# A change to a kernel

A Trainium2 kernel in raw Bass. Each change is traced through the code before it is run; then its result is given, and at the end why.

## The inputs

The reference program's inputs, by name, type and shape:

~~~text
x: float32 [3125, 128]
src: int32 [100000]
dst: int32 [100000]
L0_gnn_Wl0: float32 [128, 256]
L0_gnn_bl0: float32 [256]
L0_gnn_Wr0: float32 [128, 256]
L0_gnn_Wl1: float32 [256, 128]
L0_gnn_bl1: float32 [128]
L0_gnn_Wr1: float32 [256, 128]
L0_gnn_scale0: float32 []
L0_gnn_scale1: float32 []
L1_gnn_in_W: float32 [128, 128]
L1_gnn_in_b: float32 [128]
L1_gnn_dn_W: float32 [3, 128, 128]
L1_gnn_dn_b: float32 [3, 128]
L1_gnn_dn_g: float32 [3, 128]
L1_gnn_dn_beta: float32 [3, 128]
L1_gnn_pool_w: float32 [3, 128]
L1_gnn_bot_W: float32 [128, 128]
L1_gnn_bot_b: float32 [128]
L1_gnn_up_W: float32 [3, 256, 128]
L1_gnn_up_b: float32 [3, 128]
L1_gnn_up_g: float32 [3, 128]
L1_gnn_up_beta: float32 [3, 128]
L1_gnn_out_W: float32 [128, 128]
L1_gnn_out_b: float32 [128]
~~~

## The kernel

This version passes the check below. Parts that the changes do not touch are left out, as marked.

~~~python
from contextlib import ExitStack
import concourse.bass as bass
from concourse import mybir
ALU = mybir.AluOpType
ACT = mybir.ActivationFunctionType
AX = mybir.AxisListType
F32 = mybir.dt.float32
F16 = mybir.dt.float16
BF16 = mybir.dt.bfloat16
FP8 = mybir.dt.float8e4
I32 = mybir.dt.int32
U32 = mybir.dt.uint32
P = 128
NODES, FEAT, EDGES = 3125, 128, 100000
TILES = -(-NODES // P)
TAIL = NODES - (TILES - 1) * P
PAD = TILES * P
BLOCKS = 7
BLOCK = 448
COLS = BLOCKS * BLOCK
assert NODES <= COLS <= PAD
WIN = 8
# ... lines 23 to 35 left out
BATCH_PAIRS = BATCH // 2
# ... lines 37 to 40 left out
BLOCK_BATCHES = BLOCK // (BATCH * WIN)
FIRST_SUMS = 4
# ... lines 43 to 45 left out
CHECK_LAG = 4
FITS = 7
EP, EC = 125, 800
DMA = 16
# ... lines 50 to 65 left out
PACKINGS = 2
LEVEL_TILES = tuple(-(-n // P) for n in LAYOUT_NODES)
PITCH = (PAD,) + tuple(n + P for n in LAYOUT_NODES[1:])
COL_BLOCKS = (tuple((b * BLOCK, BLOCK) for b in range(BLOCKS)), ((0, 391), (391, 391), (782, 390), (1172, 390))) + (((0, 391), (391, 390)),) * 2
PASSES = (((0, 4), (4, 6), (6, BLOCKS)), ((0, 2), (2, 3), (3, 4)), ((0, 1), (1, 2)), ((0, 1), (1, 2)))
X_PARTS = ((4 * P, HALF, NODES), (3 * P, 8 * P, LEVEL_NODES[1]), (2 * P, LEVEL_NODES[2]))
MOST_DEGREE_ROOT = 20.0
assert MOST_DEGREE_ROOT ** 2 > SLOTS + 1
# ... lines 74 to 79 stand in the diff
    return [(t, min(3, tiles - t)) for t in range(0, tiles, 3)]
def gather_groups(level):
    return fours(LEVEL_TILES[level + 1])
def store_groups(level):
    return {13: [(0, 5), (5, 4), (9, 4)], 7: [(0, 4), (4, 3)]}[LEVEL_TILES[level + 1]]
def half_units(level):
    units = []
    for g, (m0, n) in enumerate(store_groups(level)):
# ... lines 88 to 99 left out
def before(counts, i):
    return sum(counts[:i])
# ... lines 102 to 111 left out
WHOLE_STEPS = (4096, 256, 16, 1)
INDEX_STEPS = WHOLE_STEPS[1:]
def score_keys(level):
    return [(2 * level + half, WHOLE_STEPS) for half in range(2)]
def tie_keys(level):
    return [k for lv in range(level - 1, -1, -1) for k in score_keys(lv)] + [(6, INDEX_STEPS)]
def gnn_kernel(nc, a, out):
    with ExitStack() as ctx:
        def sb(name, shape, dt):
            return ctx.enter_context(nc.sbuf_tensor(name, shape, dt))
        def sem(name):
            return ctx.enter_context(nc.semaphore(name))
        def dram(name, shape, dt):
            return nc.dram_tensor(name, shape, dt, kind="Internal").ap()
        edges = dram("edges", (EDGES,), I32)
        edge_table = dram("edge_table", (ROWS, SLOTS), I32)
        dk_dram = dram("dk_dram", (4, 2 * TILES, P), F32)
# ... lines 129 to 135 stand in the diff
        region1, region2 = region12[:, 0:6400], region12[:, 6400:12800]
        region34 = sb("region34", [P, 12800], F32)
        parts, region3 = region34[:, 0:6400], region34[:, 6400:12800]
# ... lines 139 to 151 left out
        slot_parts = sb("slot_parts", [P, 2, TILES], I32)
# ... lines 153 to 156 left out
        node_of = sb("node_of", [P, 3, LEVEL_TILES[1]], U32)
        d_up = sb("d_up", [P, PACKINGS, LEVEL_TILES[1]], F32)
# ... lines 159 to 172 left out
        keys = sb("keys", [P, 7, TILES], F32)
# ... lines 174 to 179 left out
        block_stats = keys[:, 0:2, :].rearrange("p k t -> p (k t)")[:, 0:6 * BLOCKS].rearrange("p (b k) -> p b k", k=6)
        flag = sb("flag", [P, 1], I32)
        tie = sb("tie", [P, 1], I32)
# ... lines 183 to 185 left out
        words = adj[:, :].bitcast(F32)
        gen_cols = words[:, 0:COLS]
        gen_hot = words[:, 3200:3200 + COLS // 2].bitcast(BF16)
        gen_rows = words[:, 4800:5056].bitcast(F16)
        gen_kept = words[:, 5100:8300].bitcast(F16).rearrange("p (t c) -> p t c", t=TILES)
        gen_degrees = words[:, 8300:8300 + PAD]
        gen_src = words[:, 11500:11501].bitcast(I32)
        gen_spare = words[:, 11504:11505]
        gen_all_src, gen_all_dst = (words[:, 12000 + EC * k:12000 + EC * (k + 1)].bitcast(I32) for k in range(2))
        gen_dst_f = words[:, 11502:11503]
        gen_nodes = words[:, 11510:11510 + TILES]
# ... lines 197 to 220 left out
        new_squares = region3[:, 5008:5008 + 3 * BLOCK].rearrange("p (r n) -> p r n", r=3)
# ... lines 222 to 230 left out
        dst_in, src_in, packed = (region1[0:EP, EC * k:EC * (k + 1)].bitcast(I32) for k in range(3))
        last_window, last_f = region1[0:EP, 3456:3456 + LASTS].bitcast(I32), region1[0:EP, 3488:3488 + LASTS]
# ... lines 233 to 235 left out
        edge_rows = region2[:, 3200:3200 + GROUPS * SLOTS].bitcast(I32).rearrange("p (g s) -> p g s", g=GROUPS)
# ... lines 237 to 244 left out
        excess_junk = region3[:, 5008:5008 + TILES * BATCH * WIN // 2].bitcast(FP8).rearrange("p (t n) -> p t n", t=TILES)
        adj_words = adj[:, :].bitcast(U32).rearrange("p (t n) -> p t n", t=TILES)
        def r34(at, words):
# ... lines 248 to 262 stand in the diff
        level_agg = {("in", 0): agg_t, ("dn", 0): agg_t, ("dn", 1): r34(1664, 1562), ("dn", 2): r34(3100, 781), ("bot", 3): r34(2100, 781),
                     ("up", 2): r34(3100, 781), ("up", 1): r34(1664, 1562), ("up", 0): r34(1664, COLS), ("out", 0): agg_t}
        level_squares = {("dn", 0): squares, ("dn", 1): r34(3354, 1562), ("dn", 2): r34(3881, 781),
                         ("up", 2): r34(3881, 781), ("up", 1): r34(3354, 1562), ("up", 0): r34(4800, COLS)}
        level_parts = [r34(at, n * P).bitcast(F16).rearrange("p (t k f) -> p t k f", t=n, k=2) for at, n in zip((0, 0, 0, 1100), LEVEL_TILES)]
        level_d = [d_all, r34(6618, 1562), r34(6618, 781), r34(6618, 781)]
        level_diag = [None] + [r34(at, n * P).rearrange("p (t n) -> p t n", t=n) for at, n in ((8180, 13), (7400, 7), (7400, 7))]
        up_diag = r34(11100, 13 * P).rearrange("p (t n) -> p t n", t=13)
# ... lines 271 to 277 stand in the diff
        abs_in = r34(11200, P).rearrange("p (s f) -> p s f", s=1)
        abs_up = r34(11200, 2 * P).rearrange("p (s f) -> p s f", s=2)
        psum = ctx.enter_context(nc.psum_tensor("psum", [P, 8, 512], F32))
# ... lines 281 to 348 left out
        totals_in = sem("totals_in")
        totals_out = sem("totals_out")
        hw_ready = sem("hw_ready")
# ... lines 352 to 361 stand in the diff
        final_ready = sem("final_ready")
        final_turned = sem("final_turned")
        w2_ready = sem("w2_ready")
        stored = sem("stored")
        more_consts = sem("more_consts")
        adj_stored = sem("adj_stored")
        node_rows_out = sem("node_rows_out")
        keys_ready = sem("keys_ready")
        nodes_stored = sem("nodes_stored")
        tile_counted = sem("tile_counted")
        counts_out = sem("counts_out")
        ranks_ready = sem("ranks_ready")
        picks_ready = sem("picks_ready")
# ... lines 375 to 380 stand in the diff
        dve_turn_done = sem("dve_turn_done")
        act_turned = sem("act_turned")
        dve_turned = sem("dve_turned")
# ... lines 384 to 421 left out
        C_TILES = [LEVEL_TILES[c[1] + (c[0] == "up" and c[1] < PACKINGS)] for c in CONVS]
# ... lines 423 to 425 left out
        X_ENDS = [tuple(COL_BLOCKS[0][b1 - 1][0] + BLOCK for _, b1 in PASSES[0]) if c[0] == "in" else () if c[0] == "out"
# ... lines 427 to 430 left out
        ups = [i for i, c in enumerate(CONVS) if c[0] == "up" and c[1] < PACKINGS]
        ACT_TURNS, DVE_TURNS = ([turn_counts(lv)[e][1] for lv in range(PACKINGS)] for e in range(2))
# ... lines 433 to 435 left out
        SKIP_GROUPS = [len((threes if lv == 0 else fours)(LEVEL_TILES[lv])) for lv in range(PACKINGS)]
# ... lines 437 to 443 left out
        SRC_GATHERS = [[n for _, n in store_groups(lv)] + [0] * 3 for lv in range(PACKINGS)]
        ROW_GATHERS = [[len(range(2 * g, min(2 * g + 2, LEVEL_TILES[lv + 1]))) for g in range(7)] for lv in range(PACKINGS)]
        HALF_STORES = [[len(half_parts(lv)) * ((len(store_groups(lv)) + 1 - k) // 2) for k in range(2)] for lv in range(PACKINGS)]
        def x_arrived(i, t):
            return before(C_X, i) + 1 + sum(end <= t * P for end in X_ENDS[i][:-1])
        def src_arrived(level, g):
            return DMA * sum(SRC_GATHERS[lv][g] for lv in range(level + 1))
        def rows_arrived(turn, g):
            return DMA * sum(ROW_GATHERS[k][g] for k in range(turn + 1))
        def half_saved(level, g):
            return DMA * (before([h[g % 2] for h in HALF_STORES], level) + len(half_parts(level)) * (g // 2 + 1))
        def src_block(level, m):
            at, words = gathered_src[level]
            return region12[:, at + m * words:at + (m + 1) * words]
        def dst_block(level, n):
# ... lines 459 to 465 stand in the diff
            return LEVEL_TILES[level] * 2 * (b1 - b0)
        def half_rows(level, g):
            words = store_groups(level)[g][1] * P // 4
            return r34(half_at[level][g % 2], LEVEL_TILES[level] * words).rearrange("p (d w) -> p d w", w=words)
        def turn_unit(level, u):
# ... lines 471 to 473 left out
            if u < len(halves):
                g, d0, count, at, n = halves[u]
                to = half_rows(level, g).bitcast(FP8)[:, d0:d0 + count, at * P:(at + n) * P]
                return e, k, bank, to, psum[:, bank, 0:count * n * P].rearrange("p (d n) -> p d n", d=count)
            n, g = full_units(level)[u - len(halves)]
            m0, count = gather_groups(level)[g]
            to = packed_adj[level + 1][:, m0:m0 + count, n * P:(n + 1) * P]
            return e, k, bank, to, psum[:, bank, 0:count * P].rearrange("p (d n) -> p d n", d=count)
# ... lines 482 to 499 left out
        def _(sp):
# ... lines 501 to 514 left out
            def store_tiles(t0, t1):
                sp.dma_start(out[t0 * P:t1 * P, :].rearrange("(t p) f -> p t f", p=P),
                             nodebuf[:, t0 * P:t1 * P].rearrange("p (t f) -> p t f", f=FEAT)).then_inc(stored, DMA)
# ... lines 518 to 525 stand in the diff
                sp.dma_start(dk_dram[0], dk_rows).then_inc(dk_out, DMA)
                sp.wait_ge(dk_out, DMA)
                row = dk_dram[0].rearrange("(v t) p -> v (t p)", v=2)
                sp.wait_ge(proj_done, 2 * TILES)
                sp.wait_ge(blocks_out, BLOCKS * FIRST_UNIT)
                sp.dma_start(d_all, row[0:1, 0:COLS].broadcast_to((P, COLS))).then_inc(db_in, DMA)
# ... lines 532 to 538 stand in the diff
                            last = max(u for u, unit in enumerate(units) if unit[0] == g and unit[1] < d1) + 1
                            sp.wait_ge(act_turned, before(ACT_TURNS, lv) + (last + 1) // 2)
                            sp.wait_ge(dve_turned, before(DVE_TURNS, lv) + last // 2)
                            sp.dma_start(half_table[lv].rearrange("(d p) w -> p d w", p=P)[:, d0:d1, m0 * P // 4:(m0 + n) * P // 4],
                                         half_rows(lv, g).bitcast(I32)[:, d0:d1, :]).then_inc(half_stored[g % 2], DMA)
                    if lv < PACKINGS - 1:
                        sp.wait_ge(act_turned, before(ACT_TURNS, lv + 1))
                        sp.wait_ge(dve_turned, before(DVE_TURNS, lv + 1))
                        sp.dma_start(adj_table[lv + 1].rearrange("(t p) w -> p t w", p=P), packed_adj[lv + 1].bitcast(I32)).then_inc(adj_stored, DMA)
# ... lines 548 to 588 left out
        def _(pool):
# ... lines 590 to 604 left out
            for n, step in enumerate(WHOLE_STEPS):
                pool.iota(steps_iota[:, n, :], pattern=[[step, FAN]], base=-sum(WHOLE_STEPS[:n]), channel_multiplier=0,
                          allow_small_or_imprecise_dtypes=True).then_inc(consts_ready, 1)
            pool.iota(keys[:, 6, :], pattern=[[-P, TILES]], base=4095, channel_multiplier=-1,
# ... lines 609 to 627 left out
            with pool.If(general < 1):
                def gather(to, table, rows, signal):
                    pool.indirect_dma_start(out=to, out_offset=None, in_=table,
                                            in_offset=bass.IndirectOffsetOnAxis(ap=rows, axis=0)).then_inc(signal, DMA)
                pool.wait_ge(node_rows_out, L_RAW[0])
                for lv in range(PACKINGS):
# ... lines 634 to 645 stand in the diff
                        gather(dst_block(lv, n).bitcast(I32), half_table[lv], node_of[:, lv, n:n + 1], rows_gathered[n // 2])
                for t, signal in enumerate(UP_SIGNALS):
                    if t == 0:
# ... lines 649 to 653 left out
                    gather(up_block(0, t).bitcast(I32), adj_table[0], node_of[:, 0, t:t + 1], up_gathered[signal])
# ... lines 655 to 708 left out
        def _(dve):
            steps = [0]
            def step(ins):
                ins.then_inc(dve_step, 1)
                steps[0] += 1
                dve.wait_ge(dve_step, steps[0])
            def rsqrt(to, of, half):
                v = nc.vector
                step(v.tensor_scalar(half.bitcast(I32), of.bitcast(I32), 1, None, ALU.logical_shift_right))
                step(v.tensor_scalar(to.bitcast(I32), half.bitcast(I32), -1.0, RSQRT_MAGIC, ALU.mult, ALU.add))
                for _ in range(3):
                    step(v.tensor_tensor(half, to, to, ALU.mult))
                    step(v.scalar_tensor_tensor(half, half, -0.5, of, ALU.mult, ALU.mult))
                    step(v.scalar_tensor_tensor(to, half, 1.5, to, ALU.add, ALU.mult))
# ... lines 723 to 728 left out
            def layernorm(src, to, junk, n):
# ... lines 730 to 738 left out
                return nc.vector.scalar_tensor_tensor(tiles(to), tiles(src), 0.0, per_node(inv), ALU.max, ALU.mult)
            def fit_powers(c0, c1, psum_cols):
# ... lines 741 to 743 left out
                step(nc.vector.tensor_scalar(bits.bitcast(I32), bits.bitcast(I32), 0x7F800000, None, ALU.bitwise_and))
                step(nc.vector.tensor_scalar(f.bitcast(I32), bits.bitcast(I32), -1.0, float(268 << 23), ALU.mult, ALU.add))
                step(nc.vector.tensor_scalar(u.bitcast(I32), f.bitcast(I32), -1.0, float(254 + 3 << 23), ALU.mult, ALU.add))
# ... lines 747 to 786 left out
            def edge_keys(g):
                dve.wait_ge(gathered[g], DMA)
                low, high, dest = (work[k].bitcast(I32) for k in range(3))
# ... lines 790 to 838 left out
            def general_degrees(level):
# ... lines 840 to 843 left out
                for b in range(BLOCKS):
                    nc.vector.tensor_copy(gen_degrees[:, b * BLOCK:(b + 1) * BLOCK], psum[:, b, 0:BLOCK]).then_inc(gen_degrees_back, 1)
# ... lines 846 to 865 left out
            def first_agg(to):
                return lambda b: nc.vector.tensor_scalar(to[:, b * BLOCK:(b + 1) * BLOCK], psum[:, b, 0:BLOCK],
                                                         1.0 / (UNIT_SCALE * COUNT), None, ALU.mult)
            def project(layer, width, bias, factor, to):
                for t in range(TILES):
# ... lines 871 to 874 left out
                    nc.vector.scalar_tensor_tensor(to[:, t, :], psum[:, t % 4, 0:width], factor[:, t:t + 1], tmp,
# ... lines 876 to 894 left out
            step(nc.vector.tensor_scalar(magnitude.bitcast(I32), vecs[:].bitcast(I32), 0x7FFFFFFF, None, ALU.bitwise_and))
# ... lines 896 to 904 left out
            nc.vector.tensor_scalar(abs_w.bitcast(I32), weights[:].bitcast(I32), 0x7FFFFFFF, None, ALU.bitwise_and).then_inc(abs_ready, 1)
# ... lines 906 to 930 left out
            def tanh(to, x, p, x2):
# ... lines 932 to 938 left out
                step(v.tensor_scalar(to, x2, TANH_Q[0], None, ALU.mult))
                for c in TANH_Q[1:-1]:
                    step(v.scalar_tensor_tensor(to, to, c, x2, ALU.add, ALU.mult))
                step(v.tensor_scalar(to, to, TANH_Q[-1], None, ALU.add))
                step(v.reciprocal(x2, to))
                step(v.tensor_tensor(to, p, x2, ALU.mult))
                step(v.tensor_scalar(to, to, BELOW_1, -BELOW_1, ALU.min, ALU.max))
                step(v.tensor_scalar(p, x, TANH_CLAMP, 1.0 - BELOW_1, ALU.is_ge, ALU.mult))
                step(v.tensor_tensor(to, to, p, ALU.add))
                step(v.tensor_scalar(p, x, -TANH_CLAMP, 1.0 - BELOW_1, ALU.is_le, ALU.mult))
                step(v.tensor_tensor(to, to, p, ALU.subtract))
            def second_layer(norm1):
# ... lines 951 to 953 left out
                for b0, b1 in ((0, 4), (4, BLOCKS)):
                    blocks_of(2, b0, b1, first_agg(agg1t[:, 1, :]))
                    for b in range(b0, b1):
                        dve.wait_ge(sq_ready, 2 * BLOCKS + b + 1)
                        block = agg_squares[:, b * BLOCK:(b + 1) * BLOCK]
# ... lines 959 to 1004 left out
            def first_layer():
# ... lines 1006 to 1016 left out
                step(v.tensor_copy(total, psum[:, 7, BLOCK:BLOCK + TILES]))
# ... lines 1018 to 1053 left out
            def layers(by_edges):
# ... lines 1055 to 1115 left out
                def choose(level):
# ... lines 1117 to 1123 left out
                    sign, bits = p.bitcast(I32), th.bitcast(I32)
# ... lines 1125 to 1127 left out
                    step(v.tensor_scalar(keys[:, 2 * level, :], sign, 32769.0, None, ALU.add))
                    step(v.tensor_scalar(sign, bits, 0xFFFF, None, ALU.bitwise_and))
                    step(v.tensor_scalar(keys[:, 2 * level + 1, :], sign, 1.0, None, ALU.add))
# ... lines 1131 to 1135 left out
                    def narrow(which, steps, step, total):
                        step(v.tensor_tensor(key, keys[:, which, :], equal, ALU.mult))
                        skipped = len(WHOLE_STEPS) - len(steps)
                        step(v.memset(base, 1.0 + sum(WHOLE_STEPS[:skipped])))
                        for n, size in enumerate(steps):
                            step(v.scalar_tensor_tensor(
                                compare_buf, key.rearrange("p (o t) -> p o t", o=1).broadcast_to((P, FAN, TILES)), base,
                                steps_iota[:, skipped + n, :].rearrange("p (j o) -> p j o", o=1).broadcast_to((P, FAN, TILES)),
                                ALU.subtract, ALU.is_ge))
                            total(v.tensor_reduce(search[:, 16:16 + FAN], compare_buf, AX.X, ALU.add))
                            step(v.tensor_scalar(search[:, 48:48 + FAN], psum[:, 7, 0:FAN], need, 0.0, ALU.is_ge, ALU.add, accum_out=count))
                            step(v.scalar_tensor_tensor(base, count, float(size), base, ALU.mult, ALU.add))
                        step(v.tensor_scalar(base, base, -float(sum(WHOLE_STEPS)), None, ALU.add))
                        step(v.tensor_scalar(above, key, base, 0.0, ALU.is_gt, ALU.add, accum_out=search[:, 16:17]))
                        total(v.tensor_scalar(equal, key, base, 0.0, ALU.is_equal, ALU.add, accum_out=search[:, 17:18]))
                        step(v.tensor_tensor(chosen, chosen, above, ALU.add))
                        step(v.tensor_tensor(need, need, psum[:, 7, 0:1], ALU.subtract))
# ... lines 1153 to 1156 left out
                    for which, steps in score_keys(level):
                        narrow(which, steps, step, total)
# ... lines 1159 to 1161 left out
                    with dve.If(tied > 0):
                        tie_counts = [0, 0]
                        def tie_link(ins):
# ... lines 1165 to 1167 left out
                        def tie_total(ins):
# ... lines 1169 to 1171 left out
                        for which, steps in tie_keys(level):
                            narrow(which, steps, tie_link, tie_total)
# ... lines 1174 to 1177 left out
                for i, (kind, level, slot, slots, norm) in enumerate(CONVS):
# ... lines 1179 to 1182 left out
                    if i in UNSCALED:
                        step(v.tensor_reduce(bounds[:, slot:slot + 1], nodes_t, AX.X, ALU.max, apply_absolute_value=True))
                        v.tensor_scalar(abs_w.bitcast(I32), weights[:].bitcast(I32), 0x7FFFFFFF, None, ALU.bitwise_and).then_inc(abs_ready, 1)
# ... lines 1186 to 1205 left out
                    blocks_of(unit, 0, BLOCKS, lambda b: v.scalar_tensor_tensor(
                        agg_t[:, b * BLOCK:(b + 1) * BLOCK], psum[:, b, 0:BLOCK], unfit[:, i:i + 1], d_all[:, b * BLOCK:(b + 1) * BLOCK],
# ... lines 1208 to 1221 left out
                    else:
# ... lines 1223 to 1227 left out
                        for c0, c1 in halves(level):
                            if level == 0:
                                v.tensor_scalar(agg_t[:, c0:c1], agg_t[:, c0:c1], minus_mean, None, ALU.add).then_inc(v_centered, 1)
                            else:
                                v.scalar_tensor_tensor(agg_t[:, c0:c1], agg_t[:, c0:c1], minus_mean, kept[:, c0:c1],
                                                       ALU.add, ALU.mult).then_inc(v_centered, 1)
                        normed = sum(c[4] is not None for c in CONVS[:i]) + 1
# ... lines 1235 to 1239 left out
                        for h, (c0, c1) in enumerate(halves(level)):
                            dve.wait_ge(relu_done, 2 * normed - 1 + h)
# ... lines 1242 to 1255 left out
            def unet():
# ... lines 1257 to 1266 left out
                def turn(level):
                    for u in range(1, turns(level), 2):
                        e, k, bank, to, source = turn_unit(level, u)
# ... lines 1270 to 1275 left out
                        v.tensor_copy(to, source, saturate=False).then_inc(dve_turned, 1)
                def pick(level):
# ... lines 1278 to 1280 left out
                    at = search_at[level]
                    compare = r34(at, FAN * tiles_here).rearrange("p (j t) -> p j t", j=FAN)
                    at += FAN * tiles_here
                    equal, key, above, chosen = (r34(at + k * tiles_here, tiles_here) for k in range(4))
# ... lines 1285 to 1290 left out
                    else:
                        dve.wait_ge(node_rows_out, before(L_RAW, level + 1))
                        step(v.tensor_scalar(x, node_rows[level][:, :, P], pool_norm[:, level:level + 1], None, ALU.mult))
                    tanh(th, x, p, x2)
                    step(v.tensor_scalar(th, th, 0.0, None, ALU.add))
                    sign, bits = p.bitcast(I32), th.bitcast(I32)
                    key_hi, key_lo = (node_rows[level][:, :, P + k] for k in range(2))
# ... lines 1298 to 1302 left out
                    step(v.tensor_scalar(key_lo, sign, 1.0, None, ALU.add))
                    if level == 0:
                        v.tensor_copy(node_rows[0][:, :, P + 3], dcol[:, 0, 0, :])
# ... lines 1306 to 1312 stand in the diff
                    step(v.tensor_copy(equal, kept))
                    step(v.memset(chosen, 0.0))
                    step(v.memset(need, float(LEVEL_NODES[level + 1])))
                    def narrow(source, steps, step, total):
                        step(v.tensor_tensor(key, source, equal, ALU.mult))
                        skipped = len(WHOLE_STEPS) - len(steps)
                        step(v.memset(base, 1.0 + sum(WHOLE_STEPS[:skipped])))
                        for n, size in enumerate(steps):
                            step(v.scalar_tensor_tensor(
                                compare, key.rearrange("p (o t) -> p o t", o=1).broadcast_to((P, FAN, tiles_here)), base,
                                steps_iota[:, skipped + n, :].rearrange("p (j o) -> p j o", o=1).broadcast_to((P, FAN, tiles_here)),
                                ALU.subtract, ALU.is_ge))
                            total(v.tensor_reduce(search[:, 16:16 + FAN], compare, AX.X, ALU.add))
                            step(v.tensor_scalar(search[:, 48:48 + FAN], psum[:, 7, 0:FAN], need, 0.0, ALU.is_ge, ALU.add, accum_out=count))
                            step(v.scalar_tensor_tensor(base, count, float(size), base, ALU.mult, ALU.add))
                        step(v.tensor_scalar(base, base, -float(sum(WHOLE_STEPS)), None, ALU.add))
                        step(v.tensor_scalar(above, key, base, 0.0, ALU.is_gt, ALU.add, accum_out=search[:, 16:17]))
                        total(v.tensor_scalar(equal, key, base, 0.0, ALU.is_equal, ALU.add, accum_out=search[:, 17:18]))
                        step(v.tensor_tensor(chosen, chosen, above, ALU.add))
                        step(v.tensor_tensor(need, need, psum[:, 7, 0:1], ALU.subtract))
# ... lines 1333 to 1342 left out
                    narrow(key_hi, WHOLE_STEPS, step, total)
                    narrow(key_lo, WHOLE_STEPS, step, total)
# ... lines 1345 to 1347 left out
                    with dve.If(tied > 0):
                        tie_counts = [0, 0]
                        def tie_link(ins):
# ... lines 1351 to 1353 left out
                        def tie_total(ins):
                            ins.then_inc(tie_in[level], 1)
                            tie_counts[1] += 1
                            dve.wait_ge(tie_out[level], tie_counts[1])
# ... lines 1358 to 1364 stand in the diff
                    v.tensor_copy(kept16[:, 0:tiles_here], chosen).then_inc(kept_ready, 1)
                    dve.wait_ge(kept_ready, level + 2)
                    if level == PACKINGS:
# ... lines 1368 to 1378 left out
                    picks = r34(picks_at[level], pairs * P).bitcast(BF16).rearrange("p (t n i) -> p t n i", n=P, i=2)
# ... lines 1380 to 1391 left out
                    v.tensor_tensor(node_of[:, level, 0:packed_tiles], above_tiles, psum[:, 6, packed_tiles:2 * packed_tiles], ALU.add
# ... lines 1393 to 1400 left out
                for lv in range(1, PACKINGS + 1):
# ... lines 1402 to 1416 left out
                def fit_first():
                    v.tensor_scalar(abs_in.bitcast(I32), weights[:, in_slot:in_slot + 1, :].bitcast(I32), 0x7FFFFFFF, None, ALU.bitwise_and
# ... lines 1419 to 1423 left out
                for i, (kind, level, slot, slots, norm) in enumerate(CONVS):
                    n_tiles = LEVEL_TILES[level]
                    x, agg = level_x[level], level_agg[kind, level]
                    d_row = late_d if kind in ("up", "out") and level == 0 else level_d[level]
                    if i in POOLED:
                        pick(level - 1)
                        if level <= PACKINGS:
                            turn(level - 1)
                        packed_degrees(level)
                    if i == 5:
                        step(v.tensor_reduce(bounds[:, slot:slot + 1], level_x[3][:, 0:LAYOUT_NODES[3]], AX.X, ALU.max, apply_absolute_value=True))
                        v.tensor_scalar(abs_up.bitcast(I32), weights[:, slot:slot + 2, :].bitcast(I32), 0x7FFFFFFF, None, ALU.bitwise_and).then_inc(abs_ready, 1)
# ... lines 1436 to 1439 left out
                    d_src = d_up[:, level, :] if i in ups else dcol[:, level, 0, :]
                    for t in range(n_src):
                        bank = 4 + t // 4 % 4
                        dve.wait_ge(hi_ready, before(C_TILES, i) + (t + 1 if i in POOLED else min(t - t % 4 + 4, n_src)))
                        source = packed_rows[level][:, t, 0:P] if i in POOLED else psum[:, bank, (t % 4) * P:(t % 4 + 1) * P]
# ... lines 1445 to 1451 stand in the diff
                        v.tensor_tensor(diag, ident[:].rearrange("p (o n) -> p o n", o=1).broadcast_to((P, n_tiles, P)), d_col,
                                        ALU.mult).then_inc(d_diag_ready, 1)
                        if i == 3:
# ... lines 1455 to 1523 left out
        def _(act):
# ... lines 1525 to 1566 left out
            adj_dests = adj[:, :].rearrange("p (t n) -> p t n", t=TILES)
# ... lines 1568 to 1574 left out
            def first_sums(b):
                act.wait_ge(sums0_done, b + 1)
                nc.scalar.activation(agg0t[:, b * BLOCK:(b + 1) * BLOCK], psum[:, 6 + b % 2, 0:BLOCK], ACT.Copy,
                                     scale=1.0 / (UNIT_SCALE * COUNT)).then_inc(sums0_out, 1)
            def sum_squares(b):
                c0, c1 = b * BLOCK, (b + 1) * BLOCK if b < BLOCKS - 1 else PAD
                act.wait_ge(sums0_out, b + 1)
                nc.scalar.activation(squares[:, c0:c1], agg0t[:, c0:c1], ACT.Square).then_inc(sq_ready, 1)
            for q in range(PAIRS):
# ... lines 1584 to 1587 left out
                b, at = divmod(q - 2 * BATCH_PAIRS * BLOCK_BATCHES - FIRST_SUMS, BATCH_PAIRS * BLOCK_BATCHES)
                if b >= 0 and at == 0:
                    first_sums(b)
                if b >= 0 and at == 1:
                    sum_squares(b)
                n, at = divmod(q + 1 - 2 * BATCH_PAIRS - CHECK_LAG, 2 * BATCH_PAIRS)
                if n >= 0 and at == 0:
# ... lines 1595 to 1665 left out
            with act.If(general < 1):
# ... lines 1667 to 1670 left out
                for b in range(2 * BLOCKS):
                    act.wait_ge(blocks_out, BLOCKS + b + 1)
                    m, c0 = b // BLOCKS, b % BLOCKS * BLOCK
                    if b >= BLOCKS + 3:
                        act.wait_ge(squares_added, b - BLOCKS - 2)
                    nc.scalar.activation(agg_squares[:, c0:c0 + BLOCK] if m == 0 else new_squares[:, b % BLOCKS % 3, :], agg1t[:, m, c0:c0 + BLOCK],
# ... lines 1677 to 1704 left out
                copy = lambda to, source, **k: nc.scalar.activation(to, source, ACT.Copy, **k)
# ... lines 1706 to 1715 left out
                def take_skip(p):
                    level, b0, b1, bank = SKIP_PASSES[p]
                    to = skip_stage if p < 2 else skip_total[level]
                    act.wait_ge(skip_summed, p + 1)
                    for b in range(b0, b1):
                        c0, width = COL_BLOCKS[level][b]
                        copy(to[:, c0:c0 + width], psum[:, bank + b - b0, 0:width], scale=unfit[:, SKIP_CONV[level]:SKIP_CONV[level] + 1]).then_inc(skip_out, 1)
                    if p == 2:
                        copy(skip_total[0][:, 0:4 * BLOCK], skip_stage).then_inc(skip_out, 1)
                normed = 0
                for i, (kind, level, slot, slots, norm) in enumerate(CONVS):
                    n_tiles = LEVEL_TILES[level]
                    x, agg = level_x[level], level_agg[kind, level]
                    if i in POOLED:
# ... lines 1730 to 1733 left out
                        for g, (t0, n) in enumerate((fours if below == 0 else threes)(LEVEL_TILES[below])):
                            act.wait_ge(hw_kept, before(L_RAW, below) + g + 1)
                            if below == 0:
                                copy(node_rows[0][:, t0:t0 + n, 0:P], psum[:, 3 + g % RAW_RING, 0:n * P].rearrange("p (t f) -> p t f", f=P)
                                     ).then_inc(node_rows_out, 1)
                            else:
                                copy(node_rows[below][:, t0:t0 + n, 0:P + 1], scored_group(below, g, n)).then_inc(node_rows_out, 1)
                        take_skip((0, 2, 3)[below])
                        for u in range(0, turns(below) if below < PACKINGS else 0, 2):
                            e, k, bank, to, source = turn_unit(below, u)
# ... lines 1744 to 1748 left out
                            if u < len(half_units(below)) and half_units(below)[u][0] >= 2:
                                g = half_units(below)[u][0]
                                act.wait_ge(half_stored[g % 2], half_saved(below, g - 2))
# ... lines 1752 to 1758 stand in the diff
                    d_src = d_up[:, level, :] if i in ups else dcol[:, level, 0, :]
                    for t in range(C_TILES[i]):
                        if i in POOLED:
                            source = packed_rows[level][:, t, 0:P]
# ... lines 1763 to 1776 left out
            with act.Else():
# ... lines 1778 to 1781 left out
                for i, (kind, level, slot, slots, norm) in enumerate(CONVS):
# ... lines 1783 to 1795 left out
                    if norm is not None:
                        normed += 1
                        for h, (c0, c1) in enumerate(halves(level)):
                            act.wait_ge(v_centered, 2 * normed - 1 + h)
# ... lines 1800 to 1804 left out
                        for h, (c0, c1) in enumerate(halves(level)):
                            nc.scalar.activation(nodes_t[:, c0:c1], agg_t[:, c0:c1], ACT.Relu, bias=vecs[:, beta:beta + 1],
                                                 scale=bn[:, 3:4]).then_inc(relu_done, 1)
# ... lines 1808 to 1817 left out
        def _(pe):
# ... lines 1819 to 1846 left out
            def first_sums(b, n0, n1):
# ... lines 1848 to 1851 left out
                for n in range(n0, n1):
                    t, k = n // 2, n % 2
                    last = pe.matmul(psum[:, 6 + b % 2, 0:BLOCK], parts0[:, t, k, :],
                                     adj[:, t * PAD + b * BLOCK:t * PAD + (b + 1) * BLOCK], start=(n == 0), stop=(n == 2 * TILES - 1))
                if n1 == 2 * TILES:
                    last.then_inc(sums0_done, 1)
            def sum_norms(t0, t1):
                pe.wait_ge(sq_ready, min(BLOCKS, -(-t1 * P // BLOCK)))
                for t in range(t0, t1):
                    last = pe.matmul(psum[:, 7, BLOCK + t:BLOCK + t + 1], squares[:, t * P:(t + 1) * P], ones[:, 0:1], start=True, stop=True)
# ... lines 1862 to 1866 left out
            for q in range(PAIRS):
# ... lines 1868 to 1872 left out
                for i in range(2):
# ... lines 1874 to 1877 left out
                    t, at = divmod(WIN * (2 * q + i), P)
                    loops = psum[:, q % BUILD_BANKS, i * KEYS:(i + 1) * KEYS].rearrange("p (j t) -> p j t", t=TILES)[:, :, t]
                    last = pe.matmul(loops, ident16[:], ident16[:, at:at + WIN], start=False, stop=True)
                last.then_inc(pair_done, 1)
                b, at = divmod(q - block_pairs - FIRST_SUMS, block_pairs)
                if b >= 0 and at < TILES:
                    first_sums(b, SUMS_PER_PAIR * at, SUMS_PER_PAIR * (at + 1))
                    sums = b * 2 * TILES + SUMS_PER_PAIR * (at + 1)
# ... lines 1886 to 1893 left out
            def general_sum(n, weight, rows):
                first = n * GEN_STEPS
                def products(lhs, k_rows, begin, end):
                    for k in range(len(lhs)):
                        for b in range(BLOCKS):
                            last = pe.matmul(psum[:, b, 0:BLOCK], lhs[k], gen_hot[0:k_rows, b * BLOCK:(b + 1) * BLOCK],
# ... lines 1900 to 1924 left out
            def fast_aggregate(unit, weight, ready, first, products=None, between=None):
                for half, (b0, b1) in enumerate(((0, 4), (4, BLOCKS))):
# ... lines 1927 to 1930 left out
                    for t in range(TILES):
# ... lines 1932 to 1935 left out
                        for k in range(2):
                            for b in range(b0, b1):
                                last = pe.matmul(psum[:, b, 0:BLOCK], weight(t, k),
                                                 adj[:, t * PAD + b * BLOCK:t * PAD + (b + 1) * BLOCK],
# ... lines 1940 to 1959 left out
            def degree_sums(level, by_edges):
# ... lines 1961 to 1975 left out
                else:
                    for d in range(TILES):
                        for t in range(TILES):
                            last = pe.matmul(psum[:, 7, d:d + 1], adj[:, t * PAD + d * P:t * PAD + (d + 1) * P], kept16[:, t:t + 1],
# ... lines 1980 to 2067 left out
            def layers(by_edges):
# ... lines 2069 to 2113 left out
                for i, (kind, level, slot, slots, norm) in enumerate(CONVS):
# ... lines 2115 to 2118 left out
                    else:
                        pe.wait_ge(xt_half, sum(c[4] is not None for c in CONVS[:i]))
# ... lines 2121 to 2159 left out
                    pe.wait_ge(weights_fit, len(CONVS) - len(UNSCALED) + sum(u <= i for u in UNSCALED))
# ... lines 2161 to 2204 left out
            def skip_sums(p, n0, n1):
                level, b0, b1, bank = SKIP_PASSES[p]
                blocks = b1 - b0
                for n in range(n0, n1):
# ... lines 2209 to 2213 left out
                    rows = adj[:, t * PAD + c0:t * PAD + c0 + width] if level == 0 else packed_adj[1][:, t, c0:c0 + width]
# ... lines 2215 to 2220 left out
            def pack(level, below, b_tiles, n_tiles, groups):
# ... lines 2222 to 2232 left out
                picks = r34(picks_at[below], -(-b_tiles // 2) * P).bitcast(BF16).rearrange("p (t n i) -> p t n i", n=P, i=2)
                for t in range(b_tiles):
                    last = pe.matmul(psum[:, 6, 0:2 * n_tiles].rearrange("p (k m) -> p k m", k=2), picks[:, t // 2, :, t % 2], found[:, t, :, 0:n_tiles],
# ... lines 2236 to 2243 left out
                def sum_degrees(n):
# ... lines 2245 to 2251 left out
                    for m in range(n_tiles):
                        last = pe.matmul(psum[:, 6, 64 + n:65 + n], packed_adj[level][:, m, n * P:(n + 1) * P],
                                         ones_col[:] if m < n_tiles - 1 else last_real[:, below:level],
                                         start=(m == 0), stop=(m == n_tiles - 1))
                    return last
                for u in range(turns(below)):
# ... lines 2258 to 2268 left out
                    if u < len(halves):
                        g, d0, count, m_at, n = halves[u]
                        m0 = store_groups(below)[g][0] + m_at
                        pe.wait_ge(src_gathered[g], src_arrived(below, g))
                        for d in range(d0, d0 + count):
                            for m in range(m0, m0 + n):
                                at = ((d - d0) * n + m - m0) * P
                                last = pe.matmul(psum[:, bank, at:at + P], src_block(below, m).bitcast(FP8)[:, d * P:(d + 1) * P], ident_h[:],
# ... lines 2277 to 2287 left out
                sum_degrees(n_tiles - 2)
                sum_degrees(n_tiles - 1).then_inc(packed_deg, 1)
# ... lines 2290 to 2298 left out
            def spin(count):
                for n in range(count):
                    pe.matmul(psum[:, 7, 32:32 + BLOCK], ident_h[:], adj[:, 0:BLOCK], start=True, stop=True)
            def unet():
# ... lines 2303 to 2305 left out
                for i, (kind, level, slot, slots, norm) in enumerate(CONVS):
                    n_tiles, here = LEVEL_TILES[level], level_parts[level]
                    groups = fours(n_tiles)
# ... lines 2309 to 2317 left out
                    if i in POOLED:
# ... lines 2319 to 2354 left out
                        if below == PACKINGS:
                            pe.wait_ge(skip_out, SKIP_OUT[3])
                            pe.wait_ge(node_rows_out, before(L_RAW, level))
                            for d in range(n_tiles):
                                for t in range(n_tiles):
                                    last = pe.matmul(psum[:, 6, 64 + d:65 + d], packed_adj[level][:, t, d * P:(d + 1) * P], kept16[:, t:t + 1],
                                                     start=(t == 0), stop=(t == n_tiles - 1))
                            last.then_inc(packed_deg, 1)
                        else:
                            pack(level, below, b_tiles, n_tiles, groups)
# ... lines 2365 to 2375 left out
                    def products(g):
# ... lines 2377 to 2381 left out
                        for t in range(t0, t0 + n):
                            at = psum[:, 4 + g % 4, (t - t0) * P:(t - t0 + 1) * P]
                            if kind == "up" and i not in ups:
                                pe.wait_ge(xt_ready, whole)
                                pe.matmul(at, level_x[level][:, t * P:(t + 1) * P], weights[:, slot + 1, :], start=True, stop=False)
                                last = pe.matmul(at, level_x[level + 1][:, t * P:(t + 1) * P], weights[:, slot, :], start=False, stop=True)
# ... lines 2388 to 2456 left out
~~~

## The check

Each version is built for the chip and then run in the instruction-level simulator with its race detector on. The run must end, and the outputs must be finite and agree with the reference within bounds. A version can fail by a data race, a semaphore race, a deadlock, NaN or inf, wrong values, a read of memory that it has not written, or a refusal by the build. The simulator fills memory that was never written with NaN and refuses most reads of bytes that still belong to an earlier tile.

## Change 1, to the kernel above

~~~diff
--- before.py
+++ after.py
@@ -74,6 +74,8 @@
 TURN_BANKS = 3
 ROW = (PAD, 13 * P, 7 * P, 4 * P)
 NODE_ROW = (P + 4, P + 6, P + 6)
+BOTH_ROW = 944
+assert BOTH_ROW >= PAD // 4 + NODE_ROW[0]
 def fours(tiles):
     return [(t, min(4, tiles - t)) for t in range(0, tiles, 4)]
 def threes(tiles):
@@ -129,7 +131,8 @@
         xs_dram = dram("xs_dram", (3, P, PAD), F32)
         adj_table = [dram(f"adj_table{lv}", (LEVEL_TILES[lv] * P, ROW[lv] // 4), I32) for lv in range(PACKINGS)]
         half_table = [dram(f"half_table{lv}", (LEVEL_TILES[lv] * P, ROW[lv + 1] // 4), I32) for lv in range(PACKINGS)]
-        node_table = [dram(f"node_table{lv}", (LEVEL_TILES[lv] * P, NODE_ROW[lv]), F32) for lv in range(PACKINGS)]
+        both_table = dram("both_table", (LEVEL_TILES[0] * P, BOTH_ROW), F32)
+        node_table = [None] + [dram(f"node_table{lv}", (LEVEL_TILES[lv] * P, NODE_ROW[lv]), F32) for lv in range(1, PACKINGS)]
         gen_table = {n: dram(f"gen_table{n}", (PAD, n), F16) for n in (256, 512)}
         adj = sb("adj", [P, TILES * PAD], FP8)
         region12 = sb("region12", [P, 12800], F32)
@@ -248,15 +251,17 @@
             return region34[:, at:at + words]
         def fp8_rows(at, words):
             return region12[:, at:at + words].bitcast(FP8)
-        gathered_src = [(0, 800), (0, 416), (0, 224)]
+        gathered_src = [(0, BOTH_ROW), (0, 416), (0, 224)]
         gathered_dst = [(0, 416), (2912, 224), (896, 128)]
         packed_adj = [None] + [fp8_rows(at, LEVEL_TILES[lv] * ROW[lv] // 4).rearrange("p (t n) -> p t n", n=ROW[lv])
                                for lv, at in ((1, 5408), (2, 10816))]
         packed_adj.append(packed_adj[2])
-        half_at = ((3828, 7828), (6618, 8282), (6618, 7514))
+        half_at = ((3808, 7808), (6618, 8282), (6618, 7514))
         node_rows = [r34(0, LEVEL_TILES[lv] * NODE_ROW[lv]).rearrange("p (t f) -> p t f", f=NODE_ROW[lv]) for lv in range(3)]
         packed_rows = [None] + [r34(at, LEVEL_TILES[lv] * NODE_ROW[lv - 1]).rearrange("p (t f) -> p t f", f=NODE_ROW[lv - 1])
-                                for lv, at in ((1, 11028), (2, 2100))] + [node_rows[2]]
+                                for lv, at in ((1, 1664), (2, 2100))] + [node_rows[2]]
+        gathered_rows = region12[:, 0:LEVEL_TILES[1] * BOTH_ROW].rearrange("p (t w) -> p t w", w=BOTH_ROW)[:, :, PAD // 4:PAD // 4 + NODE_ROW[0]]
+        packed_keys = keys[:, 2:6, 0:LEVEL_TILES[1]].rearrange("p k t -> p t k")
         search_at = (3328, 1768, 952)
         picks_at = (11028, 3100, 1100)
         level_x = [nodes_t, r34(4928, PITCH[1]), r34(8300, PITCH[2]), r34(3100, PITCH[3])]
@@ -271,7 +276,7 @@
         late_d = r34(9664, COLS)
         skip_raw = r34(9530, 13 * P)
         skip_parts = [ap.bitcast(F16).rearrange("p (t k f) -> p t k f", t=n, k=2) for ap, n in ((nodebuf[:], TILES), (r34(4928, 13 * P), 13))]
-        skip_stage = region12[:, 10816:10816 + 4 * BLOCK]
+        skip_stage = r34(11008, 4 * BLOCK)
         skip_total = [nodebuf[:, 0:COLS], r34(9530, LAYOUT_NODES[1])]
         up_block_at = ((2912, 3712, 4512, 10816, 11616, 0, 800, 1600, 5408, 6208, 7008, 7808, 8608), tuple(416 * m for m in range(7)))
         out_bias = r34(4800, P)
@@ -352,10 +357,9 @@
         hw_kept = sem("hw_kept")
         hi_ready = sem("hi_ready")
         lo_ready = sem("lo_ready")
-        v_centered = sem("v_centered")
+        v_centered = both_stored = sem("v_centered_or_both_stored")
         v_squared = sem("v_squared")
         coef_ready = sem("coef_ready")
-        relu_done = sem("relu_done")
         xs_out = sem("xs_out")
         weights_fit = sem("weights_fit")
         xs_in = sem("xs_in")
@@ -375,6 +379,7 @@
         nodes_found = sem("nodes_found")
         nodes_known = sem("nodes_known")
         nodes_gathered = sem("nodes_gathered")
+        rows_moved = relu_done = sem("rows_moved_or_relu_done")
         rows_gathered = [sem(f"rows_gathered{n}") for n in range(len(SUMS))]
         src_gathered, up_gathered = rows_gathered[7:10], rows_gathered[10:16]
         act_turn_done = sem("act_turn_done")
@@ -459,7 +464,7 @@
             at, words = gathered_dst[level]
             return region12[:, at + n * words:at + (n + 1) * words]
         def up_block(level, t):
-            at, words = up_block_at[level][t], gathered_src[level][1]
+            at, words = up_block_at[level][t], ROW[level] // 4
             return region12[:, at:at + words]
         def skip_sizes(p):
             level, b0, b1, bank = SKIP_PASSES[p]
@@ -518,8 +523,10 @@
             def store_tail():
                 sp.dma_start(out[whole:NODES, :], nodebuf[0:TAIL, whole:PAD]).then_inc(stored, DMA)
             with sp.If(general < 1):
-                sp.dma_start(adj_table[0].rearrange("(t p) w -> p t w", p=P),
-                             adj[:, :].bitcast(I32).rearrange("p (t w) -> p t w", t=TILES)).then_inc(adj_stored, DMA)
+                adj_rows = adj[:, :].bitcast(I32).rearrange("p (t w) -> p t w", t=TILES)
+                both_rows = both_table.rearrange("(t p) w -> p t w", p=P)
+                sp.dma_start(both_rows[:, :, 0:PAD // 4].bitcast(I32), adj_rows).then_inc(both_stored, DMA)
+                sp.dma_start(adj_table[0].rearrange("(t p) w -> p t w", p=P), adj_rows).then_inc(adj_stored, DMA)
                 sp.wait_ge(centered, 3)
                 sp.dma_start(xs_dram[0], nodebuf[:]).then_inc(xs_out, DMA)
                 sp.wait_ge(dkrows_ready, 1)
@@ -532,7 +539,8 @@
                 for lv in range(PACKINGS):
                     sp.wait_ge(node_rows_out, before(L_RAW, lv + 1))
                     sp.wait_ge(keys_ready, lv + 1)
-                    sp.dma_start(node_table[lv].rearrange("(t p) f -> p t f", p=P), node_rows[lv]).then_inc(nodes_stored, DMA)
+                    to = both_rows[:, :, PAD // 4:PAD // 4 + NODE_ROW[0]] if lv == 0 else node_table[lv].rearrange("(t p) f -> p t f", p=P)
+                    sp.dma_start(to, node_rows[lv]).then_inc(nodes_stored, DMA)
                     units = half_units(lv)
                     for g, (m0, n) in enumerate(store_groups(lv)):
                         for d0, d1 in half_parts(lv):
@@ -634,12 +642,25 @@
                     tiles_up = LEVEL_TILES[lv + 1]
                     pool.wait_ge(nodes_known, lv + 1)
                     pool.wait_ge(adj_stored, DMA * (lv + 1))
+                    if lv == 0:
+                        pool.wait_ge(both_stored, DMA)
+                        pool.wait_ge(nodes_stored, DMA)
                     for g, (m0, n) in enumerate(store_groups(lv)):
                         for m in range(m0, m0 + n):
-                            gather(src_block(lv, m).bitcast(I32), adj_table[lv], node_of[:, lv, m:m + 1], src_gathered[g])
-                    pool.wait_ge(nodes_stored, DMA * (lv + 1))
-                    for m in range(tiles_up):
-                        gather(packed_rows[lv + 1][:, m, :], node_table[lv], node_of[:, lv, m:m + 1], nodes_gathered)
+                            if lv == 0:
+                                gather(src_block(0, m), both_table, node_of[:, 0, m:m + 1], src_gathered[g])
+                            else:
+                                gather(src_block(lv, m).bitcast(I32), adj_table[lv], node_of[:, lv, m:m + 1], src_gathered[g])
+                    if lv == 0:
+                        for g in range(len(store_groups(0))):
+                            pool.wait_ge(src_gathered[g], src_arrived(0, g))
+                        pool.tensor_copy(packed_rows[1][:, :, 0:P], gathered_rows[:, :, 0:P]).then_inc(rows_moved, 1)
+                        pool.tensor_copy(packed_keys, gathered_rows[:, :, P:P + 4]).then_inc(rows_moved, 1)
+                        pool.wait_ge(rows_moved, 2)
+                    else:
+                        pool.wait_ge(nodes_stored, DMA * (lv + 1))
+                        for m in range(tiles_up):
+                            gather(packed_rows[lv + 1][:, m, :], node_table[lv], node_of[:, lv, m:m + 1], nodes_gathered)
                     for g in range(len(store_groups(lv))):
                         pool.wait_ge(half_stored[g % 2], half_saved(lv, g))
                     for n in range(tiles_up):
@@ -1306,7 +1327,7 @@
                         v.tensor_copy(node_rows[0][:, :, P + 2], keys[:, 6, :]).then_inc(keys_ready, 1)
                     elif level == 1:
                         v.tensor_copy(node_rows[1][:, :, P + 5], dcol[:, 1, 0, 0:tiles_here])
-                        v.tensor_copy(node_rows[1][:, :, P + 2:P + 5], packed_rows[1][:, :, P:P + 3]).then_inc(keys_ready, 1)
+                        v.tensor_copy(node_rows[1][:, :, P + 2:P + 5], packed_keys[:, :, 0:3]).then_inc(keys_ready, 1)
                     else:
                         dve.sem_inc(keys_ready, 1)
                     base, need, count = search[:, 0:1], search[:, 1:2], search[:, 2:3]
@@ -1358,7 +1379,7 @@
                         if level == 0:
                             narrow(keys[:, 6, :], INDEX_STEPS, tie_link, tie_total)
                         for column in range((0, 3, 5)[level]):
-                            narrow(packed_rows[level][:, :, P + column], INDEX_STEPS if column == (0, 2, 4)[level] else WHOLE_STEPS, tie_link, tie_total)
+                            narrow(packed_keys[:, :, column] if level == 1 else packed_rows[level][:, :, P + column], INDEX_STEPS if column == (0, 2, 4)[level] else WHOLE_STEPS, tie_link, tie_total)
                     step(v.tensor_tensor(chosen, chosen, equal, ALU.add))
                     if level == PACKINGS:
                         step(v.tensor_copy(dcol[:, level + 1, 1, 0:tiles_here], chosen))
@@ -1445,7 +1466,7 @@
                         v.scalar_tensor_tensor(level_parts[level][:, t, 1, :], source, d_src[:, t:t + 1], level_parts[level][:, t, 0, :],
                                                ALU.mult, ALU.subtract).then_inc(lo_ready, 1)
                     if i in POOLED and level <= PACKINGS:
-                        step(v.tensor_copy(d_up[:, level - 1, 0:n_tiles], packed_rows[level][:, :, P + (3 if level == 1 else 5)]))
+                        step(v.tensor_copy(d_up[:, level - 1, 0:n_tiles], packed_keys[:, :, 3] if level == 1 else packed_rows[level][:, :, P + 5]))
                     if level > 0:
                         d_col = dcol[:, level, 0, 0:n_tiles].rearrange("p (t o) -> p t o", o=1).broadcast_to((P, n_tiles, P))
                         diag = up_diag if kind == "up" and level == 1 else level_diag[level]
@@ -1752,7 +1773,7 @@
                             act.wait_ge(act_turn_done, k + 1)
                             copy(to, source, saturate=False).then_inc(act_turned, 1)
                         if below < PACKINGS:
-                            act.wait_ge(nodes_gathered, DMA * sum(LEVEL_TILES[1:level + 1]))
+                            act.wait_ge(*((rows_moved, 2) if level == 1 else (nodes_gathered, DMA * LEVEL_TILES[2])))
                         else:
                             act.wait_ge(node_rows_out, before(L_RAW, level))
                         act.wait_ge(packed_d, level)
~~~

### Trace

1. Hunks in order.
 - `BOTH_ROW = 944`; the assert needs 800 + 132 = 932.
 - DRAM `both_table` replaces `node_table[0]`.
 - Level-0 source blocks widen from 800 to 944 words. `half_at[0]` moves to (3808, 7808) and `packed_rows[1]` moves from 11028 to 1664. New views: `gathered_rows`, and `packed_keys` in `keys[:, 2:6, 0:13]`.
 - `skip_stage` moves from region12 at 10816 to `r34(11008, 1792)`.
 - `both_stored` shares `v_centered`; `rows_moved` shares `relu_done`.
 - `up_block` takes `ROW[level] // 4`.
 - SP stores the adjacency twice, and level-0 node rows go into `both_table`.
 - Pool gathers joint rows, waits for them, copies out rows and keys, and counts `rows_moved`.
 - DVE reads `packed_keys`. ACT waits `rows_moved` 2 or `nodes_gathered` 112.

2. Widths. `up_block` at level 0 gets PAD // 4 = 800 and at level 1 gets 1664 // 4 = 416, as before. The 13 source blocks occupy 13 × 944 = 12272 words of region12's 12800, so they fit. `src_block(0, m).bitcast(FP8)` has 3776 columns; PE reads `d * P` up to 3200, the adjacency part only.

3. Does anything live in region12 collide with the new end at 12272? Blocks formerly ended at 10400. `packed_adj[2]` at 10816 is filled only in the next packing. The old `skip_stage` there has moved. Destination blocks (2912 to 8320) are gathered after `half_saved`, when the sources have been turned and stored; `gathered_rows` is also finished by then because of `pool.wait_ge(rows_moved, 2)`. Earlier owners of 10400 to 12272 stand in left-out lines.

4. Waits before the gather. SP writes adjacency words under `both_stored` and node words under `nodes_stored`. Pool waits `both_stored` 16, `nodes_stored` 16 and `adj_stored` 16 before the first gather. The Trainium skill's DMA page says only the full semaphore increment means the data landed; each of these is the first increment of its count in this branch, so both written parts are complete.

5. Words 932 to 943 of every `both_table` row: who writes them? `both_rows[:, :, 0:PAD // 4]` covers 0 to 799, and the node store covers 800 to 931. No printed line writes the last 12. `gather(src_block(0, m), both_table, ...)` moves whole 944-word rows, so the DMA copies unwritten DRAM into the tail of each SBUF block. Consumers: PE uses words 0 to 799, and `gathered_rows` uses 800 to 931. No arithmetic takes the tail. A strict reading of the check would object to the transfer itself; otherwise the NaN stays unused. This stays an open risk.

6. Counts. `src_arrived(0, g)` is 80, 64, 64, and Pool waits all three before copying. Its copies stay in SBUF, which is legal for GpSimd. `rows_moved` reaches 2 after both complete. `nodes_gathered` now receives only level 1's seven gathers, 7 × 16 = 112, matching ACT's `DMA * LEVEL_TILES[2]`.

7. Shared semaphores. The printed uses of `v_centered` and `relu_done` are in `layers` and ACT's `Else`, the general path. `both_stored` and `rows_moved` are counted under `general < 1`. Whether `unet` also uses those two names lies in left-out lines, so no fault can be set down from the print.

8. Keys. The Pool copy takes columns P to P+3: hi, lo, index and degree. DVE reads columns 0:3 for `node_rows[1]`, column 3 for `d_up`, and 0, 1, 2 in ties, with `INDEX_STEPS` at column 2. These match the old P offsets. The first DVE use follows `hi_ready`, which follows ACT's `rows_moved` wait. Printed writers of `keys` rows 2 to 5 are in the general path, and `block_stats` is in rows 0 and 1. The index row 6 is untouched.

9. New `packed_rows[1]`: 1664 to 1664 + 13 × 132 = 3380. It overlaps `node_rows[0]` (0 to 3300), whose store is awaited through `nodes_stored`, and the search from 3328, whose DVE work produces `node_of` first. `level_parts[1]` ends at exactly 1664. `level_agg["dn", 1]` starts at 1664 but follows the row conversion, and the later key reads moved to `keys`. That placement holds.

10. Halves. Group 0 is 25 × 160 = 4000 words, 3808 to 7808. Group 1 is 25 × 128 = 3200, 7808 to 11008, flush with the new `skip_stage`. If FAN is 16, `chosen` ends at 3328 + 400 + 100 = 3828 and overlaps the first 20 words. Half rows, however, come only after gathers indexed by the finished `node_of`, so the search is over.

11. `skip_stage` is 11008 to 12800 in region34. Who else is there? `picks_at[0]` is still 11028: 25 tiles give 13 pairs × 128 = 1664 words, 11028 to 12692. DVE writes these in `pick(0)` and PE reads them in `pack`. The old stage was in the other buffer, so this aliasing is new.

12. Is the aliasing ordered? ACT's level-0 sequence is `node_rows_out`, then `take_skip((0, 2, 3)[below])`, then the turns. `take_skip(0)` waits only `skip_summed` 1 and writes `skip_stage` from its first block. It has no printed wait for DVE's picks or for PE's use of them. It would be safe if PE finishes pass 0 after the `picks` matmuls. Passes 2 and 3 are taken at the same point of later levels, which suits sums run while DVE searches. In that case ACT stores pass 0 while nothing orders it with DVE's later writes to 11028 onward.

13. Consequence of step 12: the stage must survive until pass 2's `copy(skip_total[0][:, 0:4 * BLOCK], skip_stage)`, one level later. Picks written in between would replace aggregates. The call placing `skip_sums(0, ...)` is left out, so this is probable and not proved.

14. A second overlap: `skip_raw` is 9530 to 11194, which includes the stage's first 186 words. Its writers and their time are not printed. `abs_up` and `up_diag` are used later, after the stage has been copied.

15. Weighing. Joint rows, key columns and gather counts trace correctly. The 12 unwritten words are read on every schedule but feed no computation. The heaviest suspicion is the moved `skip_stage`, sharing bytes with level-0 picks without a printed ordering line. The forecast is a data race there, with moderate confidence because PE's placement of pass 0 is not visible.

Verdict before the run: it fails with a data race (chance of passing: 42 in 100).

### Result

The version produced NaN or inf.

~~~text
NonfiniteError: both_table has 1536 nan elements, 1.2711864406779663% of the runs that the gather moves
~~~

## Trying a fix

Step 5 found it: 12 unwritten words per `both_table` row, times 128 rows of one gather, are the message's 1536 nan elements, and 12 / 944 is its 1.27 percent. `BOTH_ROW` must be the 932 words that the two stores fill, so that whole-row gathers stay.

~~~diff
--- before.py
+++ after.py
@@ -75,6 +75,6 @@
 ROW = (PAD, 13 * P, 7 * P, 4 * P)
 NODE_ROW = (P + 4, P + 6, P + 6)
-BOTH_ROW = 944
-assert BOTH_ROW >= PAD // 4 + NODE_ROW[0]
+BOTH_ROW = PAD // 4 + NODE_ROW[0]
+assert BOTH_ROW == 932
 def fours(tiles):
     return [(t, min(4, tiles - t)) for t in range(0, tiles, 4)]
~~~

Words 0 to 799 and 800 to 931 now cover each row, and both stores are awaited before the first gather. Thirteen blocks end at 12116 instead of 12272, and each starts at a multiple of 16 bytes, so views and counts hold. The risk left is `skip_stage` at 11008 to 12800, which shares bytes with the level-0 picks at 11028 to 12692; its ordering likely rests on left-out PE lines. That keeps the chance moderate. Chance of passing: 66 in 100.

The patched version passed the check.

The run confirms that rows of 932 words pass and that the kept placement of `skip_stage` raises no race in the simulator; the patched version was not run on a chip. The patch cures the fault: no gather moves an unwritten word. It gives up only the 12 words of row padding and keeps the joint gather. The forecast's ordering of `skip_stage` guessed at left-out PE lines, and said so.

## Why change 1 failed

The rule that decides the case comes from the check: never-written memory holds NaN, and the run shows that a gather out of DRAM is judged on every element it moves, whether or not an instruction computes with it. Before the change each level-0 row was as wide as its one store: `adj_table[0]` at `ROW[0] // 4`, `node_table[0]` at `NODE_ROW[0]`.

By the printed readers only the checker objects. On a chip the tail would be unused leftover bytes (not run).

The trace in hindsight. Step 5 had the finding but set it down as "an open risk", because no arithmetic takes the tail. Step 15 ranked it below a race that step 13 called "not proved". The assumption was that NaN is judged only where a compute instruction uses it, while the stated check also fails a read of unwritten memory, and a gather reads its source. The printed `assert` allowed the gap, which the first gather meets on every schedule.

Steps 11 to 13 and 15 favoured a race between `skip_stage = r34(11008, 4 * BLOCK)` and the level-0 picks. The overlap of addresses is real, but an absent printed wait was taken as likely disorder. The patched version keeps that placement and passed with the race detector on, so the forecast race is not supported in the simulator. Step 14's 186-word overlap with `skip_raw` also remains there.

Step 3 misplaced the level-0 destination blocks: `gathered_dst[0]` is `(0, 416)`, so the 13 blocks lie at 0 to 5408, not 2912 to 8320. The order that the step relied on is unaffected.

To carry over. When a table's row is padded beyond the parts stored in it and a gather moves whole rows, compare the row width with the sum of the stored widths. Count unwritten padding as a certain failure of this check, even when no later instruction uses it.
